# A change to a kernel

A Trainium2 kernel in raw Bass. Each change is traced through the code before it is run; then its result is given, and at the end why.

## The inputs

From the reference program:

~~~python
kernel_name = 'mk_gnn_resnorm_d4_gnn_r16_a645b5'
~~~

The reference program's inputs, by name, type and shape:

~~~text
x: float32 [3125, 64]
src: int32 [100000]
dst: int32 [100000]
edge_attr_4: float32 [100000, 4]
edge_type_9: int32 [100000]
node_vec: float32 [3125]
L0_gnn_Wq: float32 [64, 64]
L0_gnn_bq: float32 [64]
L0_gnn_Wk: float32 [64, 64]
L0_gnn_bk: float32 [64]
L0_gnn_Wv: float32 [64, 64]
L0_gnn_bv: float32 [64]
L0_gnn_Wo: float32 [64, 64]
L0_gnn_bo: float32 [64]
L0_gnn_Wf: float32 [64, 64]
L0_gnn_bf: float32 [64]
L0_gnn_gamma: float32 [64]
L0_gnn_beta: float32 [64]
L1_gnn_W: float32 [64, 64]
L1_gnn_We: float32 [3, 64]
L1_gnn_be: float32 [64]
L1_gnn_Wpre: float32 [192, 64]
L1_gnn_bpre: float32 [64]
L1_gnn_Wpost: float32 [832, 64]
L1_gnn_bpost: float32 [64]
L1_gnn_Wih: float32 [64, 192]
L1_gnn_bih: float32 [192]
L1_gnn_Whh: float32 [64, 192]
L1_gnn_bhh: float32 [192]
L2_gnn_W1a: float32 [64, 128]
L2_gnn_b1a: float32 [128]
L2_gnn_W1b: float32 [128, 128]
L2_gnn_b1b: float32 [128]
L2_gnn_W2a: float32 [128, 128]
L2_gnn_b2a: float32 [128]
L2_gnn_W2b: float32 [128, 128]
L2_gnn_b2b: float32 [128]
L2_gnn_Wlin: float32 [128, 64]
L2_gnn_blin: float32 [64]
L3_gnn_weights: float32 [3, 18, 64, 64]
L3_gnn_biases: float32 [3, 18, 64]
~~~

## The kernel

This version passes the check below. Parts that the changes do not touch are left out, as marked.

~~~python
from contextlib import ExitStack, nullcontext
import concourse.bass as bass
from concourse import mybir
F32 = mybir.dt.float32
BF16 = mybir.dt.bfloat16
I32 = mybir.dt.int32
I16 = mybir.dt.int16
U8 = mybir.dt.uint8
ALU = mybir.AluOpType
ACT = mybir.ActivationFunctionType
X_AXIS = mybir.AxisListType.X
P = 128
N, E, C, R = 3125, 100000, 64, 9
NB = 25
NP = NB * P
NV = N // NB
HEADS, HD = 4, 16
SLOTS = 16
SUB = 4
REC = 6
EP, EW = 80, 1250
ROW = 125
NROW = E // ROW
NSTAGE = 2
STEPS = 6400
SP_ = STEPS // P
HT, HI = 16, 25
GT = 9
GW = GT * P
KEY = 4096.0
BIG = 1.0e30
EPS = 1e-5
KV = 2 * C + 2
GROUPS = [list(range(g, min(g + 4, NB))) for g in range(0, NB, 4)]
PAIRS = [list(range(g, min(g + 2, NB))) for g in range(0, NB, 2)]
def build(nc, a, out):
    dram = lambda name, shape, dt=F32: nc.dram_tensor(name, shape, dt, kind="Internal").ap()
# ... lines 38 to 42 left out
    step_tab = dram("step_tab", [STEPS], I16)
# ... lines 44 to 50 left out
    with ExitStack() as ctx:
        sb = lambda name, shape, dt=F32: ctx.enter_context(nc.sbuf_tensor(name, shape, dt))
        sem = lambda name: ctx.enter_context(nc.semaphore(name))
        arena = sb("arena", [P, 26600])
        def at(off, parts, *shape, dt=F32):
            n = 1
            for s in shape:
                n *= s
            v = arena[0:parts, off:off + n]
            if dt != F32:
                v = v.bitcast(dt)
            if len(shape) == 2:
                v = v.rearrange("p (a b) -> p a b", b=shape[1])
            if len(shape) == 3:
                v = v.rearrange("p (a b c) -> p a b c", b=shape[1], c=shape[2])
            return v
# ... lines 67 to 78 left out
        G = [at(0, P, SLOTS, KV), at(2080, P, SLOTS, KV)]
        G1 = [at(0, P, SLOTS, C), at(2080, P, SLOTS, C)]
        G3 = [at(0, P, SLOTS, 2 * C), at(2080, P, SLOTS, 2 * C)]
        prod = at(4160, P, SLOTS, 2 * C)
        weighted = at(6208, P, SLOTS, C + HEADS)
        ownR = at(7296, P, NB, 3 * C)
        accV = at(12100, P, NB, C + HEADS)
        onehot = at(13800, P, 4 * GW, dt=BF16).rearrange("p (r s c) -> p r s c", r=2, s=4)
        colI = at(18408, P, GW // 2, dt=I16)
        atS = at(23450, P, NP // 2, dt=BF16)
        packed = at(25050, P, GW, dt=I32)
# ... lines 90 to 113 left out
        T1 = sb("T1", [P, NP])
        T2 = sb("T2", [P, NP])
        xN = sb("xN", [P, NB, C])
        x1R = sb("x1R", [P, NB, C])
        stepW = sb("step_word", [1, STEPS + 1], I16)
        stage = T2[:, 0:NSTAGE * 8 * C].rearrange("p (s b c) -> p s b c", s=NSTAGE, b=2)
        accT = sb("accT", [P, NB, R])
        histo = sb("histo", [P, NB * R])
        rec = [sb(f"rec{u}", [P, SLOTS, REC], I32) for u in range(2)]
        win = [sb(f"win{u}", [P, 1], I32) for u in range(2)]
        digit = sb("digit", [P, SLOTS])
        codes = sb("codes", [P, NB, 2])
        identB = sb("identB", [P, P], BF16)
        masks = [sb(f"mask{u}", [P, SLOTS])[:] for u in range(2)]
# ... lines 128 to 136 left out
        red = sb("red", [P, 2 * C + 4])
# ... lines 138 to 144 left out
        zerosb = sb("zerosb", [P, GW // 3], BF16)
        ident = sb("ident", [P, P])
# ... lines 147 to 149 left out
        slotF = sb("slotF", [P, SLOTS])
# ... lines 151 to 168 left out
        totI = sb("totI", [P, 3], I32)
# ... lines 170 to 194 left out
        tp = ctx.enter_context(nc.psum_tensor("tp", [P, 2, 512], F32))
        mm = ctx.enter_context(nc.psum_tensor("mm", [P, 2, 512], F32))
        l3 = ctx.enter_context(nc.psum_tensor("l3", [P, 3, 512], F32))
        hist = ctx.enter_context(nc.psum_tensor("hist", [P, 512], F32))
# ... lines 199 to 210 left out
        steps_done, steps_out, steps_in = sem("steps_done"), sem("steps_out"), sem("steps_in")
# ... lines 212 to 229 left out
        codes_done, codes_out = sem("codes_done"), sem("codes_out")
        col_ready = sem("col_ready")
        oh_ready, oh_summed = sem("oh_ready"), sem("oh_summed")
        a_copied, a_bytes = sem("a_copied"), sem("a_bytes")
        at_full, at_ready, at_out = sem("at_full"), sem("at_ready"), sem("at_out")
        at_in = [sem(f"at_in{k}") for k in range(5)]
        parts_ready, conv_full, conv_evac = sem("parts_ready"), sem("conv_full"), sem("conv_evac")
# ... lines 237 to 243 left out
            def __init__(self, name):
                self.win_ready = sem(name + "_win_ready")
                self.rec_landed = [sem(f"{name}_rec_landed{u}") for u in range(2)]
                self.rows_landed = [sem(f"{name}_rows_landed{u}") for u in range(2)]
                self.rec_used = sem(name + "_rec_used")
                self.free = sem(name + "_free")
        LOOP0, LOOP1, LOOP2, LOOP3 = (Gather(f"loop{n}") for n in range(4))
        block = ctx.enter_context(nc.Block())
        NCONST = 11
        NW = 42
        RANK_DVE = 12
        TP_H1 = 8 * len(GROUPS)
        MM_MLP = [2 * len(GROUPS) + 1 + len(GROUPS) + 3 * len(PAIRS), 5 * len(GROUPS) + 1 + len(GROUPS) - len(GROUPS) + 3 * len(PAIRS)]
        tmin_small = at(26575, EP, 10)
        hsrc_q = at(20250, ROW, NROW, dt=I32)
        WMAX = 64 * (NB - 1) + 32 + SLOTS
        block_of = lambda word: nc.s_assert_within(word >> 6, 0, NB - 1)
        finished = lambda word: nc.s_assert_within(word >> 6, 1, NB - 1)
        at_banks = [tp[:, 0], tp[:, 1], mm[:, 0], mm[:, 1]]
        conv_banks = [l3[:, 0], l3[:, 1], l3[:, 2], hist[:], mm[:, 1]]
        a_blk = T2[:, 0:3 * GW // 2].bitcast(BF16).rearrange("p (k c) -> p k c", k=3)
        K_, CNT_, START_, END_, DEG_, KEYN_, NKEY_, RANK_, RA_, RB_, DEGR_, PTR_, REM_, MAXD_, NIT_, ZP_, SAFE_, HAS_, RATIO_, MU_, VAR_, STD_, LOGD_, CNTT_ = range(24)
        S = lambda k: small[:, k, :]
        SI = lambda k: smallI[:, k, :]
        def bc(ap2, n):
            return ap2.unsqueeze(2).to_broadcast([ap2.shape[0], ap2.shape[1], n])
        def bm(ap2, n):
            return ap2.unsqueeze(1).to_broadcast([ap2.shape[0], n, ap2.shape[1]])
        @block.sync
        def _(sp):
            dma = sp.dma_start
            row = lambda v: v.rearrange("(a n) -> a n", a=1)
            dma(dst_sb, a["dst"].rearrange("(p n) -> p n", p=EP)).then_inc(edges_in, 16)
            dma(src_sb, a["src"].rearrange("(p n) -> p n", p=EP)).then_inc(edges_in, 16)
            dma(typ_sb, a["edge_type_9"].rearrange("(p n) -> p n", p=EP)).then_inc(edges_in, 16)
            dma(attr_sb, a["edge_attr_4"].rearrange("(p n) c -> p n c", p=EP)).then_inc(edges_in, 16)
            sp.wait_ge(pads_clear, 1)
            dma(xN[0:NV], a["x"].rearrange("(p b) c -> p b c", b=NB)).then_inc(x_in, 16)
            dma(nv[0:NV], a["node_vec"].rearrange("(p b) -> p b", b=NB)).then_inc(x_in, 16)
            sp.wait_ge(tmin_cast, 1)
            dma(tmin_tab.rearrange("(p n) -> p n", p=EP), tmin_small).then_inc(tmin_out, 16)
            sp.wait_ge(tmin_out, 16)
            dma(tminB, row(tmin_tab).to_broadcast([P, NROW])).then_inc(tmin_in, 16)
# ... lines 287 to 292 left out
            for k, pair in enumerate(PAIRS):
                s, b = k % NSTAGE, slice(pair[0], pair[-1] + 1)
                sp.wait_ge(stage_ready, k + 1)
                dma(kv_rows[:, b, 0:2 * C], stage[:, s, 0:len(pair), 0:2 * C]).then_inc(stage_out[s], 16)
                dma(own_rows[:, b, 0:2 * C], stage[:, s, 0:len(pair), 2 * C:]).then_inc(stage_out[s], 16)
            sp.wait_ge(start_done, 1)
            dma(start_tab[0:NP].rearrange("(p b) -> p b", b=NB), S(START_)).then_inc(start_out, 16)
            dma(start_tab[NP:].rearrange("(a n) -> a n", a=1), totF[0:1, 1:2]).then_inc(start_out, 16)
            sp.wait_ge(start_out, 32)
            dma(S(END_), start_tab[1:].rearrange("(p b) -> p b", b=NB)).then_inc(end_in, 16)
            sp.wait_ge(key_done, 1)
            dma(key_tab.rearrange("(p b) -> p b", b=NB), S(KEYN_)).then_inc(key_out, 16)
            sp.wait_ge(key_out, 16)
            dma(keyB, row(key_tab).to_broadcast([P, NP])).then_inc(key_in, 16)
            sp.wait_ge(codes_done, 1)
            dma(kv_rows[:, :, 2 * C:], codes[:]).then_inc(codes_out, 16)
            sp.wait_ge(info_out, 16 * NB)
            dma(infoR[:], info_tab.rearrange("(p b) c -> p b c", b=NB)).then_inc(info_in, 16)
            sp.wait_ge(steps_done, 1)
            dma(step_tab.rearrange("(p n) -> p n", p=P), tabI[:]).then_inc(steps_out, 16)
            sp.wait_ge(steps_out, 16)
            dma(stepW[:, 1:], row(step_tab)).then_inc(steps_in, 16)
            dma(hsrc, a["src"].rearrange("(p n) -> p n", p=ROW)).then_inc(hist_in, 16)
            dma(htyp, a["edge_type_9"].rearrange("(p n) -> p n", p=ROW)).then_inc(hist_in, 16)
            for b in range(NB):
                sp.wait_ge(at_ready, b + 2)
                dma(at_tab[b], atS).then_inc(at_out, 16)
            sp.wait_ge(hist_done, 1)
            dma(cnt_tab.rearrange("(p b) c -> p b c", b=NB),
# ... lines 322 to 325 left out
            with sp.If(big < 1):
                for s in range(2 * NB):
                    if s >= 5:
                        sp.wait_ge(conv_full, s - 4)
                    dma(atL[s % 5], at_tab[s % NB]).then_inc(at_in[s % 5], 16)
        @block.gpsimd
        def _(pool):
# ... lines 333 to 354 left out
            def gather(dst, table, index):
                return pool.indirect_dma_start(dst, None, table, offs(ap=index, axis=0))
            def scatter(table, index, src, **kw):
                return pool.indirect_dma_start(table, offs(ap=index, axis=0), src, None, **kw)
# ... lines 359 to 370 left out
            for b in range(NB):
                gather(ownR[:, b], own_tab, infoR[:, b, 0:1]).then_inc(own_in, 16)
            def gather_loop(L, buf, table):
                pairs = pool.value_load(totI[0:1, 0:1], min_val=HI + 1, max_val=STEPS // 2 - 1)
                pool.wait_ge(L.win_ready, 1)
                gather(rec[0][:].rearrange("p s c -> p (s c)"), rec_tab, win[0][:]).then_inc(L.rec_landed[0], 16)
                with pool.Fori(0, pairs) as i:
                    for u in range(2):
                        word = pool.value_load(stepW[0:1, bass.ds(2 * i + u + 1, 1)], min_val=0, max_val=WMAX)
                        left = word & 31
                        pool.wait_ge(L.rec_landed[u], 16 * (i + 1))
                        pool.wait_ge(L.free, 2 * i + u + 1)
                        pool.sem_inc(pool_steps, 1)
                        for s in range(SLOTS // SUB):
                            if s == 2:
                                pool.wait_ge(L.win_ready, 2 * i + u + 2)
                                pool.wait_ge(L.rec_used, 2 * i + u + 1)
                                pool.sem_inc(pool_steps, 1)
                                gather(rec[1 - u][:].rearrange("p s c -> p (s c)"), rec_tab,
                                       win[1 - u][:]).then_inc(L.rec_landed[1 - u], 16)
                            with (pool.If(left >= s * SUB + 1) if s else nullcontext()):
                                for j in range(s * SUB, s * SUB + SUB):
                                    gather(buf[u][:, j], table, rec[u][:, j, 0:1]).then_inc(
                                        L.rows_landed[u], 16)
                pool.wait_ge(L.rec_landed[0], 16 * (pairs + 1))
                pool.sem_inc(pool_steps, 1)
            pool.wait_ge(steps_in, 16)
            pool.iota(colI, pattern=[[1, GW]], base=0, channel_multiplier=0,
                      allow_small_or_imprecise_dtypes=True).then_inc(col_ready, 1)
            pool.wait_ge(w_spread, 1)
            pool.affine_select(out=Wslots[:], in_=Wslots[:], compare_op=ALU.is_ge, fill=0.0, base=0,
# ... lines 402 to 434 left out
        def _(pe):
            ring = {"tp": 0, "mm": 0}
            def transpose_group(aps):
                k = ring["tp"]
                if k >= 2:
                    pe.wait_ge(tp_evac, k - 1)
                for j, ap in enumerate(aps):
                    last = pe.transpose(tp[0:ap.shape[1], k % 2, j * P:(j + 1) * P], ap, ident[:])
                last.then_inc(tp_full, 1)
                ring["tp"] = k + 1
            def transpose_all(src, w=None):
                for g in GROUPS:
                    transpose_group([src(b) for b in g])
                pe.wait_ge(tp_evac, ring["tp"])
            def product_group(parts):
                k = ring["mm"]
                if k >= 2:
                    pe.wait_ge(mm_evac, k - 1)
                for rows, cols, terms in parts:
                    for t, (l, r) in enumerate(terms):
                        last = pe.matmul(mm[0:rows, k % 2, cols[0]:cols[1]], l, r,
                                         start=(t == 0), stop=(t == len(terms) - 1))
                last.then_inc(mm_full, 1)
                ring["mm"] = k + 1
# ... lines 459 to 476 left out
            pe.matmul(l3[:, 1, NB:2 * NB], bcast[:, 0], triE[:], start=True, stop=True)
            pe.matmul(l3[:, 1, 2 * NB:3 * NB], bcast[:, 1], ident[0:NB, 0:NB], start=True, stop=True).then_inc(
                cum_full, 1)
            def clear_counts():
                for j in range(3):
                    pe.matmul(l3[:, j, 0:GW // 3], zerosb[:, 0:P], zerosb[:], start=True, stop=True)
            def transpose_counts(done):
                pe.wait_ge(at_ready, done)
                pe.wait_ge(a_bytes, done)
                for t in range(NB):
                    bank = at_banks[t // 8].bitcast(BF16)
                    k, c = divmod(t, GT)
                    last = pe.transpose(bank[:, (t % 8) * P:(t % 8 + 1) * P], a_blk[:, k, c * P:(c + 1) * P], identB[:])
                last.then_inc(at_full, 1)
            pe.wait_ge(tp_evac, ring["tp"])
            pe.wait_ge(mm_evac, ring["mm"])
            pe.wait_ge(steps_in, 16)
            pe.wait_ge(oh_ready, 1)
            clear_counts()
            pe.drain().then_inc(at_full, 1)
            pairs = pe.value_load(totI[0:1, 0:1], min_val=HI + 1, max_val=STEPS // 2 - 1)
            with pe.Fori(0, pairs) as i:
                for u in range(2):
                    word = pe.value_load(stepW[0:1, bass.ds(2 * i + u + 1, 1)], min_val=0, max_val=WMAX)
                    new = word & 32
                    with pe.If(new > 0):
                        pe.wait_ge(a_copied, finished(word))
                        clear_counts()
                    for q in range(4):
                        pe.wait_ge(oh_ready, 8 * i + 4 * u + q + 2)
                        for j in range(4):
                            for b3 in range(3):
                                last = pe.matmul(l3[:, b3, 0:GW // 3], identB[:],
                                                 onehot[:, q % 2, j, b3 * (GW // 3):(b3 + 1) * (GW // 3)],
                                                 start=False, stop=True, skip_group_check=True)
                        last.then_inc(oh_summed, 1)
                    with pe.If(new > 0):
                        transpose_counts(finished(word))
            transpose_counts(NB)
# ... lines 516 to 529 left out
            def step1(i, u, with_hist):
                pe.wait_ge(attrs_ready, 2 * i + u + 1)
                pe.matmul(tp[0:3 * SLOTS, u, 0:P], eam[u].rearrange("p s k -> p (s k)"), ident[:],
                          start=True, stop=True).then_inc(attrsT_full, 1)
                pe.wait_ge(attrsT_ready, 2 * i + u + 1)
                pe.wait_ge(h_ready, 2 * i + u + 1)
                for j in range(2):
                    last = pe.matmul(mm[:, j, :], eaT[u], Wslots[:, 8 * j:8 * j + 8].rearrange("p s c -> p (s c)"),
                                     start=True, stop=True)
                last.then_inc(edge_terms, 1)
                for q in range(4 if with_hist else 0):
                    pe.wait_ge(hist_oh, 8 * i + 4 * u + q + 2)
                    for j in range(4):
                        last = pe.matmul(hist[:, 0:NB * R], oh_lo[:, q % 2, j], oh_hi[:, q % 2, j],
                                         start=False, stop=True, skip_group_check=True)
                    last.then_inc(hist_mm, 1)
                pe.wait_ge(sq_ready, 2 * i + u + 1)
                pe.wait_ge(sums_used, 2 * i + u + 1)
                for s in range(SLOTS):
                    last = pe.matmul(l3[:, u, 0:2 * C], ident[:], hh[u][:, s], start=(s == 0), stop=(s == SLOTS - 1))
                last.then_inc(sums_full, 1)
            pe.wait_ge(mm_evac, ring["mm"])
            pe.wait_ge(w_diag, 1)
            pe.wait_ge(hist_oh, 1)
            pe.matmul(hist[:, 0:NB * R], zerosb[:, 0:P], zerosb[:, 0:NB * R], start=True, stop=True)
            pe.matmul(l3[:, 1, 0:2 * C], zerosb[:, 0:P], zerosb[:, 0:2 * C], start=True, stop=True).then_inc(sums_full, 1)
            pairs = pe.value_load(totI[0:1, 0:1], min_val=HI + 1, max_val=STEPS // 2 - 1)
            with pe.Fori(0, HI) as i:
                for u in range(2):
                    step1(i, u, True)
# ... lines 560 to 582 left out
            def mlp(Wa, Wb, src, rows):
                transpose_all(src)
                for g in GROUPS:
                    product_group([(P, (0, P * len(g)), [(Wa[:], T1[0:rows, g[0] * P:(g[-1] + 1) * P])])])
                first = ring["mm"] - len(GROUPS)
                for n, g in enumerate(GROUPS):
                    pe.wait_ge(mm_evac, first + n + 1)
                    product_group([(P, (0, P * len(g)), [(Wb[:], T2[:, g[0] * P:(g[-1] + 1) * P])])])
                pe.wait_ge(mm_evac, ring["mm"])
# ... lines 592 to 627 left out
        def _(act):
            row = lambda v: v.rearrange("(a n) -> a n", a=1)
            ring = {"tp": 0, "mm": 0, "q": 0}
            def copy_transposed(dst, n, width):
                k = ring["tp"]
                act.wait_ge(tp_full, k + 1)
                act.activation(dst, tp[0:width, k % 2, 0:n], ACT.Copy).then_inc(tp_evac, 1)
                ring["tp"] = k + 1
            def copy_all(dst, width):
                for g in GROUPS:
                    copy_transposed(dst[0:width, g[0] * P:(g[-1] + 1) * P], P * len(g), width)
            def asked():
                act.wait_ge(act_q, ring["q"] + 1)
                ring["q"] += 1
            n = 0
            def w(dst, src):
                nonlocal n
                act.dma_start(dst, src).then_inc(w_in, 16)
                n += 1
# ... lines 647 to 680 left out
            for b in range(RANK_DVE, NB):
                act.activation(junk_act, keyB, ACT.Sign, bias=S(NKEY_)[:, b:b + 1], accum_out=S(RANK_)[:, b:b + 1])
                last = act.drain()
            last.then_inc(rank_act, 1)
            def copy_counts(done):
                act.activation(packed.rearrange("p (a c) -> p a c", a=3), l3[:, :, 0:GW // 3], ACT.Copy)
                act.drain().then_inc(a_copied, 1)
                act.wait_ge(at_full, done)
                act.activation(a_blk, packed.bitcast(U8).rearrange("p (c k) -> p k c", k=4)[:, 0:3],
                               ACT.Copy).then_inc(a_bytes, 1)
            def copy_tiles(done):
                act.wait_ge(at_out, 16 * done)
                act.wait_ge(at_full, done + 1)
                for j, bank in enumerate(at_banks):
                    n = min(8 * P, NP - 8 * P * j)
                    last = act.activation(atS[:, 8 * P * j:8 * P * j + n], bank[:, 0:n // 2].bitcast(BF16), ACT.Copy)
                last.then_inc(at_ready, 1)
            act.wait_ge(steps_in, 16)
            act.drain().then_inc(at_ready, 1)
            act.drain().then_inc(at_out, 16)
            pairs = act.value_load(totI[0:1, 0:1], min_val=HI + 1, max_val=STEPS // 2 - 1)
            with act.Fori(0, pairs) as i:
                for u in range(2):
                    word = act.value_load(stepW[0:1, bass.ds(2 * i + u + 1, 1)], min_val=0, max_val=WMAX)
                    new = word & 32
                    with act.If(new > 0):
                        act.wait_ge(oh_summed, 8 * i + 4 * u + 2)
                        copy_counts(finished(word))
                    act.wait_ge(score_ready, 2 * i + u + 1)
                    act.activation(expd[u][:], score[u][:], ACT.Exp, scale=1.0 / 8.0).then_inc(exp_ready, 1)
                    with act.If(new > 0):
                        copy_tiles(finished(word))
            act.wait_ge(oh_summed, 8 * pairs + 2)
            copy_counts(NB)
            copy_tiles(NB)
            copy_all(T1, C)
            def std(first=True):
                asked()
                act.activation(S(STD_), S(VAR_), ACT.Sqrt, bias=epsb[:], scale=1.0 / C).then_inc(act_r, 1)
            std()
            std()
            copy_all(T2, C)
            pairs = act.value_load(totI[0:1, 0:1], min_val=HI + 1, max_val=STEPS // 2 - 1)
            with act.Fori(0, pairs) as i:
                for u in range(2):
                    act.wait_ge(attrsT_full, 2 * i + u + 1)
# ... lines 727 to 729 left out
                    for dst, bias, ready in ((hmax[u], neg[u], hmax_ready), (hmin[u], pos[u], hmin_ready)):
                        for s in range(SLOTS):
                            last = act.activation(dst[:, s], hh[u][:, s, 0:C], ACT.Identity, bias=bias[:, s:s + 1])
                        last.then_inc(ready, 1)
            asked()
            act.activation(S(LOGD_), S(LOGD_), ACT.Ln, bias=ones[:, 0:1]).then_inc(act_r, 1)
            asked()
            act.activation(agg[:, :, 3], accS2, ACT.Sqrt, bias=epsb[:]).then_inc(act_r, 1)
            for h in range(2):
                copy_all(aggT[h], P)
# ... lines 740 to 762 left out
        def _(dve):
# ... lines 764 to 766 left out
            def mm_take(fn):
                k = ring["mm"]
                dve.wait_ge(mm_full, k + 1)
                fn(mm[:, k % 2]).then_inc(mm_evac, 1)
                ring["mm"] = k + 1
            def ask(ins):
                ins.then_inc(act_q, 1)
                ring["q"] += 1
                dve.wait_ge(act_r, ring["q"])
# ... lines 776 to 778 left out
            dve.memset(Wabm[C:C + 1, 0:2 * C], 0.0)
            dve.memset(zerosb[:], 0.0)
            dve.memset(codes[:], 1.0)
            dve.memset(stepW[:, 0:1], 0.0)
            dve.memset(totF[:, 1:2], float(E))
            dve.memset(epsb[:], EPS)
            dve.memset(accT[:], 0.0)
# ... lines 786 to 928 left out
            stt(out=code, in0=code, scalar=float(R), in1=htyp, op0=ALU.mult, op1=ALU.add)
            d().then_inc(hist_oh, 1)
            landed = [dve.alloc_register(f"rows_expected{u}") for u in range(2)]
            def wait_rows(L, i, u):
                left = dve.value_load(stepW[0:1, bass.ds(2 * i + u + 1, 1)], min_val=0, max_val=WMAX) & 31
                fours = dve.snap(((left + 3) >> 2) + (left < 1))
                dve.reg_add(landed[u], landed[u], dve.snap(fours * 64))
                dve.wait_ge(L.rows_landed[u], dve.snap(landed[u]))
            def begin_loop(L):
                for u in range(2):
                    dve.reg_mov(landed[u], 0)
                for u in range(2):
                    blk = block_of(dve.value_load(stepW[0:1, u + 1:u + 2], min_val=0, max_val=WMAX))
                    next_window(L, u, blk)
                d().then_inc(L.rec_used, 1)
                d().then_inc(L.free, 2)
            def next_window(L, u, blk):
                p_ = small[:, PTR_, bass.ds(blk, 1)]
                ts(win[u][:], p_, float(E), None, op0=ALU.min)
                d()
                ts(p_, p_, float(SLOTS), None, op0=ALU.add)
                d().then_inc(L.win_ready, 1)
            def step_head(L, i, u):
                blk = block_of(dve.value_load(stepW[0:1, bass.ds(2 * i + u + 1, 1)], min_val=0, max_val=WMAX))
                ahead = block_of(dve.value_load(stepW[0:1, bass.ds(2 * i + u + 3, 1)], min_val=0, max_val=WMAX))
                dve.wait_ge(L.rec_landed[u], 16 * (i + 1))
                next_window(L, u, ahead)
                mask = masks[u]
                r_ = small[:, REM_, bass.ds(blk, 1)]
                ts(mask, slotF[:], r_, None, op0=ALU.is_lt)
                d()
                ts(r_, r_, -float(SLOTS), None, op0=ALU.add)
                return blk
            def reset_loop():
                dve.tensor_copy(S(PTR_), infoR[:, :, 1])
                dve.tensor_copy(S(REM_), S(DEGR_))
            flat = lambda ap: ap.rearrange("p s c -> p (s c)")
            dve.wait_ge(steps_in, 16)
            dve.wait_ge(own_in, 16 * NB)
            dve.memset(accV, 0.0)
# ... lines 969 to 971 left out
            begin_loop(LOOP0)
            dve.wait_ge(steps_in, 16)
            dve.wait_ge(col_ready, 1)
            d().then_inc(oh_summed, 2)
            d().then_inc(oh_ready, 1)
            def step0(i, u):
                blk = step_head(LOOP0, i, u)
                tt(eqt[:], bm(rec[u][:, :, 5], R), bc(relF[:], SLOTS), ALU.is_equal)
                d()
                tt(eqt[:], eqt[:], bm(masks[u], R), ALU.mult)
                d()
                red_(redt[:], eqt[:], X_AXIS, ALU.add)
                d()
                t_ = accT[:, bass.ds(blk, 1), :]
                tt(t_, t_, redt[:].unsqueeze(1), ALU.add)
                wait_rows(LOOP0, i, u)
                q_ = ownR[:, bass.ds(blk, 1), 0:C].to_broadcast([P, SLOTS, C])
                tt(prod[:, :, 0:C], G[u][:, :, 0:C], q_, ALU.mult).then_inc(LOOP0.rec_used, 1)
                d()
                red_(score[u][:], prod[:, :, 0:C].rearrange("p s (h c) -> p s h c", h=HEADS), X_AXIS, ALU.add)
                d()
                ts(score[u][:], score[u][:], -40.0, 40.0, op0=ALU.max, op1=ALU.min).then_inc(score_ready, 1)
                tt(digit[:], G[u][:, :, 2 * C + 1], masks[u], ALU.mult)
                d()
                for q in range(4):
                    dve.wait_ge(oh_summed, 8 * i + 4 * u + q + 1)
                    for j in range(4):
                        s = 4 * q + j
                        last = ts(onehot[:, q % 2, j], colI, G[u][:, s, 2 * C:2 * C + 1], digit[:, s:s + 1],
                                  op0=ALU.is_equal, op1=ALU.mult)
                    last.then_inc(oh_ready, 1)
                dve.wait_ge(exp_ready, 2 * i + u + 1)
                e_ = weighted[:, :, C:C + HEADS]
                tt(e_, expd[u][:], bc(masks[u], HEADS), ALU.mult)
                d()
                tt(weighted[:, :, 0:C].rearrange("p s (h c) -> p s h c", h=HEADS),
                   G[u][:, :, C:2 * C].rearrange("p s (h c) -> p s h c", h=HEADS),
                   e_.unsqueeze(3).to_broadcast([P, SLOTS, HEADS, HD]), ALU.mult)
                d()
                red_(red[:, 0:C + HEADS], weighted.rearrange("p s c -> p c s"), X_AXIS, ALU.add)
                d()
                v_ = accV[:, bass.ds(blk, 1), :]
                tt(v_, v_, red[:, 0:C + HEADS].unsqueeze(1), ALU.add)
                d().then_inc(LOOP0.free, 1)
            pairs = dve.value_load(totI[0:1, 0:1], min_val=HI + 1, max_val=STEPS // 2 - 1)
            with dve.Fori(0, pairs) as i:
                for u in range(2):
                    step0(i, u)
            dve.wait_ge(LOOP0.rec_landed[0], 16 * (pairs + 1))
            dve.wait_ge(at_full, NB + 1)
            dve.wait_ge(at_out, 16 * (NB + 1))
            dve.memset(T2[C:C + 1], 1.0)
            flat3 = lambda ap: ap.rearrange("p b c -> p (b c)")
            scr = prod.rearrange("p s c -> p (s c)")[:, 0:NB * C].rearrange("p (b c) -> p b c", c=C)
            def layernorm(dst, src, dfin=True):
                red_(S(MU_), src, X_AXIS, ALU.add)
                d()
# ... lines 1029 to 1089 left out
            d().then_inc(h_ready, 1)
            d().then_inc(sums_used, 1)
            def add_step(g, u):
                blk = block_of(dve.value_load(stepW[0:1, bass.ds(g, 1)], min_val=0, max_val=WMAX))
                row_of = lambda acc: acc[:, bass.ds(blk, 1), :]
                dve.wait_ge(sums_full, g + 1)
                v_ = row_of(accS)
                tt(v_, v_, l3[:, u:u + 1, 0:2 * C], ALU.add).then_inc(sums_used, 1)
                dve.wait_ge(hmax_ready, g + 1)
                red_(red[:, 0:C], hmax[u].rearrange("p s c -> p c s"), X_AXIS, ALU.max)
                dve.wait_ge(hmin_ready, g + 1)
                red_(red[:, C:2 * C], hmin[u].rearrange("p s c -> p c s"), X_AXIS, ALU.min)
                d()
                v_ = row_of(accMx)
                tt(v_, v_, red[:, 0:C].unsqueeze(1), ALU.max)
                v_ = row_of(accMn)
                tt(v_, v_, red[:, C:2 * C].unsqueeze(1), ALU.min)
            def step1(i, u, with_hist):
                blk = step_head(LOOP1, i, u)
                ea = rec[u][:].bitcast(F32)
                tt(ewm[u], ea[:, :, 4], masks[u], ALU.mult)
                ts(neg[u], masks[u], 1.0, BIG, op0=ALU.subtract, op1=ALU.mult)
                ts(pos[u], masks[u], 1.0, -BIG, op0=ALU.subtract, op1=ALU.mult)
                d()
                tt(eam[u], ea[:, :, 1:4], bc(ewm[u], 3), ALU.mult).then_inc(attrs_ready, 1)
                h = hh[u][:, :, 0:C]
                wait_rows(LOOP1, i, u)
                tt(h, G1[u], aR[:, bass.ds(blk, 1), :].to_broadcast([P, SLOTS, C]), ALU.add).then_inc(
                    LOOP1.rec_used, 1)
                d().then_inc(LOOP1.free, 1)
                tt(h, h, bc(ewm[u], C), ALU.mult)
                d()
                dve.wait_ge(edge_terms, 2 * i + u + 1)
                tt(h, h, mm[:].rearrange("p a (s c) -> p (a s) c", c=C), ALU.add).then_inc(h_ready, 1)
                for q in range(4 if with_hist else 0):
                    dve.wait_ge(hist_mm, 8 * i + 4 * u + q + 1)
                    for j in range(4):
                        t = bass.ds(16 * (2 * i + u) + 4 * q + j, 1)
                        ts(oh_lo[:, q % 2, j], laneI[0:ROW], part[:, t], None, op0=ALU.is_equal)
                        last = ts(oh_hi[:, q % 2, j], codeI[0:ROW], code[:, t], None, op0=ALU.is_equal)
                    last.then_inc(hist_oh, 1)
                add_step(2 * i + u, 1 - u)
            with dve.Fori(0, HI) as i:
                for u in range(2):
                    step1(i, u, True)
            with dve.Fori(HI, pairs) as i:
# ... lines 1136 to 1138 left out
            add_step(2 * pairs, 1)
            dve.wait_ge(hist_mm, 8 * HI + 2)
            dve.tensor_copy(histo[:], hist[:, 0:NB * R]).then_inc(hist_done, 1)
            dve.wait_ge(LOOP1.rec_landed[0], 16 * (pairs + 1))
            ts(S(HAS_), S(DEGR_), 0.0, None, op0=ALU.is_gt)
            ts(S(LOGD_), S(DEGR_), 1.0, None, op0=ALU.max)
# ... lines 1145 to 1197 left out
            def sum_loop(L, buf, acc, w):
                for u in range(2):
                    dve.memset(buf[u], 0.0)
                dve.memset(acc, 0.0)
                begin_loop(L)
                pairs = dve.value_load(totI[0:1, 0:1], min_val=HI + 1, max_val=STEPS // 2 - 1)
                with dve.Fori(0, pairs) as i:
                    for u in range(2):
                        blk = step_head(L, i, u)
                        wait_rows(L, i, u)
                        tt(prod[:, :, 0:w], buf[u], bc(masks[u], w), ALU.mult).then_inc(L.rec_used, 1)
                        d()
                        red_(red[:, 0:w], prod[:, :, 0:w].rearrange("p s c -> p c s"), X_AXIS, ALU.add)
                        d()
                        v_ = acc[:, bass.ds(blk, 1), :]
                        tt(v_, v_, red[:, 0:w].unsqueeze(1), ALU.add)
                        d().then_inc(L.free, 1)
                dve.wait_ge(L.rec_landed[0], 16 * (pairs + 1))
                reset_loop()
            def conv_sums(c, src, parts, acc, w):
# ... lines 1218 to 1286 left out
INPUTS = ["x", "src", "dst", "edge_attr_4", "edge_type_9", "node_vec",
# ... lines 1288 to 1291 left out
def kernel(**inputs):
# ... lines 1293 to 1298 left out
    for name in INPUTS:
        v = np.ascontiguousarray(inputs[name])
        arrays["in_" + name] = v
        args[name] = nc.dram_tensor("in_" + name, v.shape, mb.dt.from_np(v.dtype), kind="ExternalInput").ap()
    out = nc.dram_tensor("out_0", (N, C), mb.dt.float32, kind="ExternalOutput").ap()
# ... lines 1304 to 1307 left out
~~~

## The check

Each version is built for the chip and then run in the instruction-level simulator with its race detector on. The run must end, and the outputs must be finite and agree with the reference within bounds. A version can fail by a data race, a semaphore race, a deadlock, NaN or inf, wrong values, a read of memory that it has not written, or a refusal by the build. The simulator fills memory that was never written with NaN and refuses most reads of bytes that still belong to an earlier tile.

## Change 1, to the kernel above

~~~diff
--- before.py
+++ after.py
@@ -80,9 +80,10 @@
         G1 = [at(0, P, SLOTS, C), at(2080, P, SLOTS, C)]
         G3 = [at(0, P, SLOTS, 2 * C), at(2080, P, SLOTS, 2 * C)]
         prod = at(4160, P, SLOTS, 2 * C)
-        weighted = at(6208, P, SLOTS, C + HEADS)
+        weighted = [at(6208, P, SLOTS, C + HEADS), at(21754, P, SLOTS, C + HEADS)]
         ownR = at(7296, P, NB, 3 * C)
         accV = at(12100, P, NB, C + HEADS)
+        onehotA = at(19450, P, 4 * GW // 2, dt=BF16).rearrange("p (s c) -> p s c", s=4)
         onehot = at(13800, P, 4 * GW, dt=BF16).rearrange("p (r s c) -> p r s c", r=2, s=4)
         colI = at(18408, P, GW // 2, dt=I16)
         atS = at(23450, P, NP // 2, dt=BF16)
@@ -115,13 +116,15 @@
         T2 = sb("T2", [P, NP])
         xN = sb("xN", [P, NB, C])
         x1R = sb("x1R", [P, NB, C])
-        stepW = sb("step_word", [1, STEPS + 1], I16)
+        stepW = sb("step_word", [1, STEPS], I16)
         stage = T2[:, 0:NSTAGE * 8 * C].rearrange("p (s b c) -> p s b c", s=NSTAGE, b=2)
         accT = sb("accT", [P, NB, R])
         histo = sb("histo", [P, NB * R])
         rec = [sb(f"rec{u}", [P, SLOTS, REC], I32) for u in range(2)]
         win = [sb(f"win{u}", [P, 1], I32) for u in range(2)]
-        digit = sb("digit", [P, SLOTS])
+        digit = [sb(f"digit{u}", [P, SLOTS])[:] for u in range(2)]
+        negdigit = [sb(f"negdigit{u}", [P, 4])[:] for u in range(2)]
+        negcode = [sb(f"negcode{u}", [P, 4])[:] for u in range(2)]
         codes = sb("codes", [P, NB, 2])
         identB = sb("identB", [P, P], BF16)
         masks = [sb(f"mask{u}", [P, SLOTS])[:] for u in range(2)]
@@ -230,6 +233,8 @@
         codes_done, codes_out = sem("codes_done"), sem("codes_out")
         col_ready = sem("col_ready")
         oh_ready, oh_summed = sem("oh_ready"), sem("oh_summed")
+        ohA_operands, ohA_ready, ohA_summed = sem("ohA_operands"), sem("ohA_ready"), sem("ohA_summed")
+        weighted_ready, weighted_sums = sem("weighted_ready"), sem("weighted_sums")
         a_copied, a_bytes = sem("a_copied"), sem("a_bytes")
         at_full, at_ready, at_out = sem("at_full"), sem("at_ready"), sem("at_out")
         at_in = [sem(f"at_in{k}") for k in range(5)]
@@ -261,6 +266,8 @@
         finished = lambda word: nc.s_assert_within(word >> 6, 1, NB - 1)
         at_banks = [tp[:, 0], tp[:, 1], mm[:, 0], mm[:, 1]]
         conv_banks = [l3[:, 0], l3[:, 1], l3[:, 2], hist[:], mm[:, 1]]
+        distance = T1[:, 0:GW]
+        wsum = [hist[:, 0:C + HEADS], hist[:, 256:256 + C + HEADS]]
         a_blk = T2[:, 0:3 * GW // 2].bitcast(BF16).rearrange("p (k c) -> p k c", k=3)
         K_, CNT_, START_, END_, DEG_, KEYN_, NKEY_, RANK_, RA_, RB_, DEGR_, PTR_, REM_, MAXD_, NIT_, ZP_, SAFE_, HAS_, RATIO_, MU_, VAR_, STD_, LOGD_, CNTT_ = range(24)
         S = lambda k: small[:, k, :]
@@ -311,7 +318,7 @@
             sp.wait_ge(steps_done, 1)
             dma(step_tab.rearrange("(p n) -> p n", p=P), tabI[:]).then_inc(steps_out, 16)
             sp.wait_ge(steps_out, 16)
-            dma(stepW[:, 1:], row(step_tab)).then_inc(steps_in, 16)
+            dma(stepW[:], row(step_tab)).then_inc(steps_in, 16)
             dma(hsrc, a["src"].rearrange("(p n) -> p n", p=ROW)).then_inc(hist_in, 16)
             dma(htyp, a["edge_type_9"].rearrange("(p n) -> p n", p=ROW)).then_inc(hist_in, 16)
             for b in range(NB):
@@ -371,12 +378,12 @@
             for b in range(NB):
                 gather(ownR[:, b], own_tab, infoR[:, b, 0:1]).then_inc(own_in, 16)
             def gather_loop(L, buf, table):
-                pairs = pool.value_load(totI[0:1, 0:1], min_val=HI + 1, max_val=STEPS // 2 - 1)
+                pairs = pool.value_load(totI[0:1, 0:1], min_val=HI + 1, max_val=STEPS // 2 - 8)
                 pool.wait_ge(L.win_ready, 1)
                 gather(rec[0][:].rearrange("p s c -> p (s c)"), rec_tab, win[0][:]).then_inc(L.rec_landed[0], 16)
                 with pool.Fori(0, pairs) as i:
                     for u in range(2):
-                        word = pool.value_load(stepW[0:1, bass.ds(2 * i + u + 1, 1)], min_val=0, max_val=WMAX)
+                        word = pool.value_load(stepW[0:1, bass.ds(2 * i + u, 1)], min_val=0, max_val=WMAX)
                         left = word & 31
                         pool.wait_ge(L.rec_landed[u], 16 * (i + 1))
                         pool.wait_ge(L.free, 2 * i + u + 1)
@@ -493,23 +500,33 @@
             pe.wait_ge(steps_in, 16)
             pe.wait_ge(oh_ready, 1)
             clear_counts()
+            pe.matmul(wsum[1], zerosb[:, 0:P], zerosb[:, 0:C + HEADS], start=True, stop=True)
+            pe.drain().then_inc(weighted_sums, 1)
+            pe.drain().then_inc(ohA_summed, 1)
             pe.drain().then_inc(at_full, 1)
-            pairs = pe.value_load(totI[0:1, 0:1], min_val=HI + 1, max_val=STEPS // 2 - 1)
+            pairs = pe.value_load(totI[0:1, 0:1], min_val=HI + 1, max_val=STEPS // 2 - 8)
             with pe.Fori(0, pairs) as i:
                 for u in range(2):
-                    word = pe.value_load(stepW[0:1, bass.ds(2 * i + u + 1, 1)], min_val=0, max_val=WMAX)
+                    word = pe.value_load(stepW[0:1, bass.ds(2 * i + u, 1)], min_val=0, max_val=WMAX)
                     new = word & 32
                     with pe.If(new > 0):
                         pe.wait_ge(a_copied, finished(word))
                         clear_counts()
                     for q in range(4):
-                        pe.wait_ge(oh_ready, 8 * i + 4 * u + q + 2)
+                        if q < 3:
+                            pe.wait_ge(oh_ready, 6 * i + 3 * u + q + 2)
+                        else:
+                            pe.wait_ge(ohA_ready, 2 * i + u + 1)
                         for j in range(4):
+                            hot = onehot[:, (u + q) % 2, j] if q < 3 else onehotA[:, j]
                             for b3 in range(3):
-                                last = pe.matmul(l3[:, b3, 0:GW // 3], identB[:],
-                                                 onehot[:, q % 2, j, b3 * (GW // 3):(b3 + 1) * (GW // 3)],
+                                last = pe.matmul(l3[:, b3, 0:GW // 3], identB[:], hot[:, b3 * (GW // 3):(b3 + 1) * (GW // 3)],
                                                  start=False, stop=True, skip_group_check=True)
-                        last.then_inc(oh_summed, 1)
+                        last.then_inc(oh_summed if q < 3 else ohA_summed, 1)
+                    pe.wait_ge(weighted_ready, 2 * i + u + 1)
+                    for s in range(SLOTS):
+                        last = pe.matmul(wsum[u], ident[:], weighted[u][:, s], start=(s == 0), stop=(s == SLOTS - 1))
+                    last.then_inc(weighted_sums, 1)
                     with pe.If(new > 0):
                         transpose_counts(finished(word))
             transpose_counts(NB)
@@ -553,7 +570,7 @@
             pe.wait_ge(hist_oh, 1)
             pe.matmul(hist[:, 0:NB * R], zerosb[:, 0:P], zerosb[:, 0:NB * R], start=True, stop=True)
             pe.matmul(l3[:, 1, 0:2 * C], zerosb[:, 0:P], zerosb[:, 0:2 * C], start=True, stop=True).then_inc(sums_full, 1)
-            pairs = pe.value_load(totI[0:1, 0:1], min_val=HI + 1, max_val=STEPS // 2 - 1)
+            pairs = pe.value_load(totI[0:1, 0:1], min_val=HI + 1, max_val=STEPS // 2 - 8)
             with pe.Fori(0, HI) as i:
                 for u in range(2):
                     step1(i, u, True)
@@ -698,19 +715,29 @@
             act.wait_ge(steps_in, 16)
             act.drain().then_inc(at_ready, 1)
             act.drain().then_inc(at_out, 16)
-            pairs = act.value_load(totI[0:1, 0:1], min_val=HI + 1, max_val=STEPS // 2 - 1)
+            pairs = act.value_load(totI[0:1, 0:1], min_val=HI + 1, max_val=STEPS // 2 - 8)
             with act.Fori(0, pairs) as i:
                 for u in range(2):
-                    word = act.value_load(stepW[0:1, bass.ds(2 * i + u + 1, 1)], min_val=0, max_val=WMAX)
+                    word = act.value_load(stepW[0:1, bass.ds(2 * i + u, 1)], min_val=0, max_val=WMAX)
                     new = word & 32
                     with act.If(new > 0):
-                        act.wait_ge(oh_summed, 8 * i + 4 * u + 2)
+                        act.wait_ge(ohA_summed, 2 * i + u + 1)
                         copy_counts(finished(word))
                     act.wait_ge(score_ready, 2 * i + u + 1)
                     act.activation(expd[u][:], score[u][:], ACT.Exp, scale=1.0 / 8.0).then_inc(exp_ready, 1)
+                    act.wait_ge(ohA_operands, 2 * i + u + 1)
+                    act.wait_ge(ohA_summed, 2 * i + u + 1)
+                    for j in range(4):
+                        act.activation(distance, colI, ACT.Abs, bias=negcode[u][:, j:j + 1])
+                        act.drain()
+                        last = act.activation(onehotA[:, j], distance, ACT.Relu, scale=negdigit[u][:, j:j + 1],
+                                              bias=digit[u][:, SLOTS - 4 + j:SLOTS - 3 + j])
+                        if j < 3:
+                            act.drain()
+                    last.then_inc(ohA_ready, 1)
                     with act.If(new > 0):
                         copy_tiles(finished(word))
-            act.wait_ge(oh_summed, 8 * pairs + 2)
+            act.wait_ge(ohA_summed, 2 * pairs + 1)
             copy_counts(NB)
             copy_tiles(NB)
             copy_all(T1, C)
@@ -720,7 +747,7 @@
             std()
             std()
             copy_all(T2, C)
-            pairs = act.value_load(totI[0:1, 0:1], min_val=HI + 1, max_val=STEPS // 2 - 1)
+            pairs = act.value_load(totI[0:1, 0:1], min_val=HI + 1, max_val=STEPS // 2 - 8)
             with act.Fori(0, pairs) as i:
                 for u in range(2):
                     act.wait_ge(attrsT_full, 2 * i + u + 1)
@@ -779,7 +806,6 @@
             dve.memset(Wabm[C:C + 1, 0:2 * C], 0.0)
             dve.memset(zerosb[:], 0.0)
             dve.memset(codes[:], 1.0)
-            dve.memset(stepW[:, 0:1], 0.0)
             dve.memset(totF[:, 1:2], float(E))
             dve.memset(epsb[:], EPS)
             dve.memset(accT[:], 0.0)
@@ -929,17 +955,32 @@
             stt(out=code, in0=code, scalar=float(R), in1=htyp, op0=ALU.mult, op1=ALU.add)
             d().then_inc(hist_oh, 1)
             landed = [dve.alloc_register(f"rows_expected{u}") for u in range(2)]
-            def wait_rows(L, i, u):
-                left = dve.value_load(stepW[0:1, bass.ds(2 * i + u + 1, 1)], min_val=0, max_val=WMAX) & 31
+            before = dve.alloc_register("word_before")
+            word = [dve.alloc_register(f"word{u}") for u in range(2)]
+            ahead = [dve.alloc_register(f"word_ahead{u}") for u in range(2)]
+            block_in = lambda reg: nc.s_assert_within(dve.snap(reg) >> 6, 0, NB - 1)
+            def load_word(reg, g):
+                w = dve.value_load(stepW[0:1, bass.ds(g, 1)], min_val=0, max_val=WMAX)
+                dve.reg_mov(reg, dve.snap(w))
+            def expect_rows(u):
+                left = dve.snap(word[u]) & 31
                 fours = dve.snap(((left + 3) >> 2) + (left < 1))
                 dve.reg_add(landed[u], landed[u], dve.snap(fours * 64))
+            def wait_rows(L, u):
                 dve.wait_ge(L.rows_landed[u], dve.snap(landed[u]))
+            def prepare_step(g, u):
+                load_word(ahead[u], g + 2)
+                expect_rows(u)
+            def end_step(u):
+                dve.reg_mov(before, word[u])
+                dve.reg_mov(word[u], ahead[u])
             def begin_loop(L):
+                dve.reg_mov(before, 0)
                 for u in range(2):
                     dve.reg_mov(landed[u], 0)
-                for u in range(2):
-                    blk = block_of(dve.value_load(stepW[0:1, u + 1:u + 2], min_val=0, max_val=WMAX))
-                    next_window(L, u, blk)
+                    load_word(word[u], u)
+                    next_window(L, u, block_in(word[u]))
+                prepare_step(0, 0)
                 d().then_inc(L.rec_used, 1)
                 d().then_inc(L.free, 2)
             def next_window(L, u, blk):
@@ -949,13 +990,11 @@
                 ts(p_, p_, float(SLOTS), None, op0=ALU.add)
                 d().then_inc(L.win_ready, 1)
             def step_head(L, i, u):
-                blk = block_of(dve.value_load(stepW[0:1, bass.ds(2 * i + u + 1, 1)], min_val=0, max_val=WMAX))
-                ahead = block_of(dve.value_load(stepW[0:1, bass.ds(2 * i + u + 3, 1)], min_val=0, max_val=WMAX))
+                blk = block_in(word[u])
                 dve.wait_ge(L.rec_landed[u], 16 * (i + 1))
-                next_window(L, u, ahead)
-                mask = masks[u]
+                next_window(L, u, block_in(ahead[u]))
                 r_ = small[:, REM_, bass.ds(blk, 1)]
-                ts(mask, slotF[:], r_, None, op0=ALU.is_lt)
+                ts(masks[u], slotF[:], r_, None, op0=ALU.is_lt)
                 d()
                 ts(r_, r_, -float(SLOTS), None, op0=ALU.add)
                 return blk
@@ -984,42 +1023,49 @@
                 d()
                 t_ = accT[:, bass.ds(blk, 1), :]
                 tt(t_, t_, redt[:].unsqueeze(1), ALU.add)
-                wait_rows(LOOP0, i, u)
+                add_weighted(2 * i + u, 1 - u)
+                wait_rows(LOOP0, u)
                 q_ = ownR[:, bass.ds(blk, 1), 0:C].to_broadcast([P, SLOTS, C])
                 tt(prod[:, :, 0:C], G[u][:, :, 0:C], q_, ALU.mult).then_inc(LOOP0.rec_used, 1)
+                prepare_step(2 * i + u + 1, 1 - u)
                 d()
                 red_(score[u][:], prod[:, :, 0:C].rearrange("p s (h c) -> p s h c", h=HEADS), X_AXIS, ALU.add)
                 d()
                 ts(score[u][:], score[u][:], -40.0, 40.0, op0=ALU.max, op1=ALU.min).then_inc(score_ready, 1)
-                tt(digit[:], G[u][:, :, 2 * C + 1], masks[u], ALU.mult)
-                d()
-                for q in range(4):
-                    dve.wait_ge(oh_summed, 8 * i + 4 * u + q + 1)
+                tt(digit[u], G[u][:, :, 2 * C + 1], masks[u], ALU.mult)
+                ts(negcode[u], G[u][:, SLOTS - 4:, 2 * C], -1.0, None, op0=ALU.mult)
+                d()
+                ts(negdigit[u], digit[u][:, SLOTS - 4:], -1.0, None, op0=ALU.mult).then_inc(ohA_operands, 1)
+                for q in range(3):
+                    dve.wait_ge(oh_summed, 6 * i + 3 * u + q + 1)
                     for j in range(4):
                         s = 4 * q + j
-                        last = ts(onehot[:, q % 2, j], colI, G[u][:, s, 2 * C:2 * C + 1], digit[:, s:s + 1],
+                        last = ts(onehot[:, (u + q) % 2, j], colI, G[u][:, s, 2 * C:2 * C + 1], digit[u][:, s:s + 1],
                                   op0=ALU.is_equal, op1=ALU.mult)
                     last.then_inc(oh_ready, 1)
                 dve.wait_ge(exp_ready, 2 * i + u + 1)
-                e_ = weighted[:, :, C:C + HEADS]
+                e_ = weighted[u][:, :, C:C + HEADS]
                 tt(e_, expd[u][:], bc(masks[u], HEADS), ALU.mult)
                 d()
-                tt(weighted[:, :, 0:C].rearrange("p s (h c) -> p s h c", h=HEADS),
+                tt(weighted[u][:, :, 0:C].rearrange("p s (h c) -> p s h c", h=HEADS),
                    G[u][:, :, C:2 * C].rearrange("p s (h c) -> p s h c", h=HEADS),
-                   e_.unsqueeze(3).to_broadcast([P, SLOTS, HEADS, HD]), ALU.mult)
-                d()
-                red_(red[:, 0:C + HEADS], weighted.rearrange("p s c -> p c s"), X_AXIS, ALU.add)
-                d()
-                v_ = accV[:, bass.ds(blk, 1), :]
-                tt(v_, v_, red[:, 0:C + HEADS].unsqueeze(1), ALU.add)
+                   e_.unsqueeze(3).to_broadcast([P, SLOTS, HEADS, HD]), ALU.mult).then_inc(weighted_ready, 1)
+                end_step(u)
                 d().then_inc(LOOP0.free, 1)
-            pairs = dve.value_load(totI[0:1, 0:1], min_val=HI + 1, max_val=STEPS // 2 - 1)
+            def add_weighted(g, u):
+                dve.wait_ge(weighted_sums, g + 1)
+                v_ = accV[:, bass.ds(block_in(before), 1), :]
+                tt(v_, v_, wsum[u].unsqueeze(1), ALU.add)
+            pairs = dve.value_load(totI[0:1, 0:1], min_val=HI + 1, max_val=STEPS // 2 - 8)
             with dve.Fori(0, pairs) as i:
                 for u in range(2):
                     step0(i, u)
             dve.wait_ge(LOOP0.rec_landed[0], 16 * (pairs + 1))
+            add_weighted(2 * pairs, 1)
+            d()
             dve.wait_ge(at_full, NB + 1)
             dve.wait_ge(at_out, 16 * (NB + 1))
+            dve.memset(T1[C:C + 1], 1.0)
             dve.memset(T2[C:C + 1], 1.0)
             flat3 = lambda ap: ap.rearrange("p b c -> p (b c)")
             scr = prod.rearrange("p s c -> p (s c)")[:, 0:NB * C].rearrange("p (b c) -> p b c", c=C)
@@ -1090,7 +1136,7 @@
             d().then_inc(h_ready, 1)
             d().then_inc(sums_used, 1)
             def add_step(g, u):
-                blk = block_of(dve.value_load(stepW[0:1, bass.ds(g, 1)], min_val=0, max_val=WMAX))
+                blk = block_in(before)
                 row_of = lambda acc: acc[:, bass.ds(blk, 1), :]
                 dve.wait_ge(sums_full, g + 1)
                 v_ = row_of(accS)
@@ -1113,9 +1159,10 @@
                 d()
                 tt(eam[u], ea[:, :, 1:4], bc(ewm[u], 3), ALU.mult).then_inc(attrs_ready, 1)
                 h = hh[u][:, :, 0:C]
-                wait_rows(LOOP1, i, u)
+                wait_rows(LOOP1, u)
                 tt(h, G1[u], aR[:, bass.ds(blk, 1), :].to_broadcast([P, SLOTS, C]), ALU.add).then_inc(
                     LOOP1.rec_used, 1)
+                prepare_step(2 * i + u + 1, 1 - u)
                 d().then_inc(LOOP1.free, 1)
                 tt(h, h, bc(ewm[u], C), ALU.mult)
                 d()
@@ -1129,6 +1176,7 @@
                         last = ts(oh_hi[:, q % 2, j], codeI[0:ROW], code[:, t], None, op0=ALU.is_equal)
                     last.then_inc(hist_oh, 1)
                 add_step(2 * i + u, 1 - u)
+                end_step(u)
             with dve.Fori(0, HI) as i:
                 for u in range(2):
                     step1(i, u, True)
@@ -1200,17 +1248,19 @@
                     dve.memset(buf[u], 0.0)
                 dve.memset(acc, 0.0)
                 begin_loop(L)
-                pairs = dve.value_load(totI[0:1, 0:1], min_val=HI + 1, max_val=STEPS // 2 - 1)
+                pairs = dve.value_load(totI[0:1, 0:1], min_val=HI + 1, max_val=STEPS // 2 - 8)
                 with dve.Fori(0, pairs) as i:
                     for u in range(2):
                         blk = step_head(L, i, u)
-                        wait_rows(L, i, u)
+                        wait_rows(L, u)
                         tt(prod[:, :, 0:w], buf[u], bc(masks[u], w), ALU.mult).then_inc(L.rec_used, 1)
+                        prepare_step(2 * i + u + 1, 1 - u)
                         d()
                         red_(red[:, 0:w], prod[:, :, 0:w].rearrange("p s c -> p c s"), X_AXIS, ALU.add)
                         d()
                         v_ = acc[:, bass.ds(blk, 1), :]
                         tt(v_, v_, red[:, 0:w].unsqueeze(1), ALU.add)
+                        end_step(u)
                         d().then_inc(L.free, 1)
                 dve.wait_ge(L.rec_landed[0], 16 * (pairs + 1))
                 reset_loop()
~~~

### Trace

Step 1. The hunks in order.
- Arena: `weighted` becomes two buffers, at 6208 and 21754. `onehotA` appears at 19450.
- `stepW` shrinks to STEPS. `digit` becomes two buffers, joined by `negdigit` and `negcode`.
- New semaphores: `ohA_operands`, `ohA_ready`, `ohA_summed`, `weighted_ready`, `weighted_sums`.
- `distance` aliases T1[:, 0:1152]. `wsum` is two 68-column slices of bank `hist`.
- SP and Pool: word index shifts by one. The `pairs` bound becomes STEPS // 2 - 8.
- PE: quarter q=3 reads `onehotA`, and 16 matmuls per step sum `weighted[u]`.
- ACT: builds four one-hots per step.
- DVE: step words live in registers. Three one-hot groups replace four. `add_weighted` lags a step. The ones row of T1 is rewritten.
- `add_step`, LOOP1 and `sum_loop` move to the registers.

Step 2. Do the new arena pieces overlap printed ones? `onehot` spans 13800 to 18408 and `colI` ends at 18984. `onehotA` holds 4*1152/2 = 2304 words, 19450 to 21754. `weighted[1]` holds 16*68 = 1088, ending at 22842, below `atS` at 23450. `hsrc_q` (20250 to 21050) lies inside `onehotA`. The printed end of the histogram preparation, `stt(out=code, ...)`, precedes LOOP0 on DVE. ACT writes `onehotA` only after `ohA_operands`, a later DVE increment. The places of `part`, `code`, `hsrc` and `htyp` are left out, so whether the live ones avoid the range is not decidable here.

Step 3. Are the words shifted consistently? `dma(stepW[:], row(step_tab))` puts step g at index g. Pool, PE and ACT read 2i+u. The removed memset fed only old index 0, now replaced by `reg_mov(before, 0)`. With the new bound, pairs is at most 3192. The last prepare has g = 6384 and reads 6386, under 6400.

Step 4. Do the registers hold the right words? In `begin_loop`, word0 = w0 and word1 = w1. `prepare_step(0, 0)` sets ahead0 = w2 and adds w0's rows to landed0.
- Step 0 uses w0 and w2. It prepares (1,1): ahead1 = w3, landed1 gains w1. `end_step(0)` sets before = w0, word0 = w2.
- Step 1 uses w1 and w3. It prepares (2,0): ahead0 = w4, landed0 gains w2. It ends with before = w1, word1 = w3.
- The last step over-adds one expectation to landed0, and the next `reg_mov(landed[u], 0)` discards it.

Each use as a value passes through `dve.snap`, so no stale cached value is read. `add_step` runs before `end_step`, so it sees step g-1, as old `stepW[g]` did.

Step 5. Does the three-group double buffer count correctly? Group n = 6i+3u+q uses slot (u+q)%2, which equals n%2. DVE waits `oh_summed` >= n+1 from an initial 2, so groups up to n-2 are consumed. PE waits `oh_ready` >= n+2 from an initial 1, so group n is ready. For i=1, u=1, q=0: n=9, slot 1, waits 10 and 11. This holds.

Step 6. Is the ACT path ordered? At step g ACT waits `ohA_operands` >= g+1. `digit` and `negcode` are drained before `negdigit` carries that increment. `ohA_summed` starts at 1, so >= g+1 means steps through g-1 were summed. That covers rewriting `onehotA`. It also covers `distance`: PE summed step g-1 only after `ohA_ready`, attached to the last Relu that read it. Within a step, drains stand after each Abs and after Relu for j below 3. Rewriting `digit[u]` at g+2 follows `add_weighted`, which waits `weighted_sums` >= g+3. PE's step g+1 behind it followed `ohA_ready`. No overwrite remains.

Step 7. Are the ACT values right? |col - code| is 0 or an integer of at least 1. Relu(digit - digit*dist) gives digit or 0 when digit is nonnegative. A masked slot gives 0 everywhere. `copy_counts` unpacks the sums as bytes, which needs nonnegative digits exact in bf16 already on the DVE path. Scale and bias are [P,1] operands, which the Trainium skill's ScalarE page allows, and it lists abs and relu as filler in every table set, so Exp stays loaded.

Step 8. Does the count snapshot still see the whole block? ACT now waits `ohA_summed` >= g+1. Quarter 3 is the last issued at step g-1, and the Trainium skill's TensorE page says matmuls complete in program order, so quarters 0 to 2 are in too. PE clears only after `a_copied`. The final wait is 2*pairs+1, that is 1 plus all steps.

Step 9. Do the two `wsum` slices in one bank collide? DVE reads `wsum[1-u]` at step g after `weighted_sums` >= g+1. PE next writes the bank at step g, after `weighted_ready` >= g+1. DVE increments that later than its read, with several drains between. So read and write alternate. The PSUM page's warning concerns start flags clearing bits of a group still open in the bank. Here each group of 16 is finished and evacuated before the next start, so nothing is lost.

Step 10. First and last sums? PE zeroes `wsum[1]`, drains and increments, so step 0 adds zero to block 0. After the loop, `add_weighted(2 * pairs, 1)` waits for all steps, and `before` is the last word. `d()` follows. Rewriting `weighted[u]` at g+2 waits for g+3, so PE's read of step g is complete. The later clear of `hist` follows `mm_evac` and `w_diag`. The products in between are partly left out, though DVE is what evacuates `mm` there.

Step 11. Is there a waiting cycle? Step g, new block: ACT copies counts, whose `at_full` wait refers to the previous block. It then does Exp and one-hots. PE clears, sums four quarters, sums `weighted`, then transposes. `copy_tiles` waits for that. DVE needs `exp_ready` before `weighted_ready`, and ACT issues Exp before any wait on step-g transposes. DVE at g+1 waits for sums PE issues before its transposes. No cycle appears.

Step 12. Is T1 free, and is its ones row restored? `a_blk` uses T2, so `distance` does not touch it. The first `copy_all(T1, C)` after the loop rewrites rows 0 to 63. `dve.memset(T1[C:C + 1], 1.0)` rewrites row 64 after `at_out` reaches 16*(NB+1), hence after ACT's last `distance` access. The attention output comes from DVE's `accV`, updated earlier on DVE, so a product using it follows the memset through the transposes' DVE signal, whose line is left out.

Step 13. Remaining legality. `add_weighted` takes one PSUM and one SBUF input on DVE. The fp32 matmul writes 68 columns inside one bank. SBUF growth is about a hundred bytes. `reg_mov` from a register is builder behaviour and carries no visible objection.

Step 14. No printed line yields a fault. The riskiest new access is the shared `hist` bank, closed by `pe.wait_ge(weighted_ready, 2 * i + u + 1)` standing after DVE's read. The remaining doubt is the unseen arena tenants under 19450 to 22842. The forecast is a pass.

Verdict before the run: it passes the check (chance of passing: 79 in 100).

### Result

The version passed the check.

## Why change 1 passed

A near version deadlocked:

~~~text
DeadlockException: Deadlock detected!
simulate(): machine quiescent with 41 timeline(s) still parked — deadlock:
  core 0 I-126: parked on SemWait { wait: SyncWait { sync_type: semaphore, id: 180, ant_name: Some("at_ready"), wait_mode: sem_ge_imm, wait_value: Some(2), wait_reg: None }, receive_overhead_ns: 0 }
  core 0 I-1967: parked on SemWait { wait: SyncWait { sync_type: semaphore, id: 173, ant_name: Some("ohA_ready"), wait_mode: sem_ge_reg, wait_value: None, wait_reg: Some("PE_tmp_1964") }, receive_overhead_ns: 29 }
~~~

From that version to this one:

~~~diff
--- before.py
+++ after.py
@@ -503,4 +503,5 @@
             pe.matmul(wsum[1], zerosb[:, 0:P], zerosb[:, 0:C + HEADS], start=True, stop=True)
             pe.drain().then_inc(weighted_sums, 1)
+            pe.drain().then_inc(ohA_summed, 1)
             pe.drain().then_inc(at_full, 1)
             pairs = pe.value_load(totI[0:1, 0:1], min_val=HI + 1, max_val=STEPS // 2 - 8)
~~~

The place most easily broken is the first trip round the new ACT–PE ring. At step 0 ACT runs `act.wait_ge(ohA_summed, 2 * i + u + 1)`, a wait for 1, before it builds `onehotA`. PE's loop increments `ohA_summed` only after the fourth group of matmuls, behind `pe.wait_ge(ohA_ready, 2 * i + u + 1)`. ACT raises `ohA_ready` only after that build. One credit from outside the ring is needed, and `pe.drain().then_inc(ohA_summed, 1)` gives it. It is safe because PE has read nothing from `onehotA` before step 0.

The near version differs only by lacking this line. `ohA_summed` then stays 0: ACT cannot start the build and PE cannot start its fourth group. The message prints the `ohA_ready` wait, which matches PE's (register `PE_tmp_1964`). The `at_ready` wait for 2 is likely SP's `sp.wait_ge(at_ready, b + 2)` at b = 0, downstream of `copy_tiles`. ACT's own wait is not among the two printed; it follows from the code.

The deciding rule comes from the code: a wait that asks for 1 already on the first trip, and whose only in-loop increment depends on what that wait guards, needs an initial increment. Later trips balance: at step g the credit plus g increments make g + 1.

The trace in hindsight. The forecast was right. Step 6 decided it with "`ohA_summed` starts at 1", used there to order the rewriting of `onehotA`; step 11 then found no waiting cycle. Neither quoted the priming drain or noted that the first trip hangs without it. Step 14 ranked the shared `hist` bank as riskiest, whereas the near run shows the missing credit to be fatal.



Step 2 rested on left-out arena tenants, step 10 on partly left-out products and step 12 on a left-out signal line. The pass settles for the simulated run that these caused no failure the check sees, and that the build accepted the `reg_mov` of step 13. It settles nothing about the chip.

To carry over. When part of a buffer's work moves to another engine with its own ready and consumed semaphores, run the first trip from zero and, where the producer's wait asks for 1 already on that trip, find the increment outside the ring that lets the producer start.
